# A change to a kernel

A Trainium2 kernel in Tile for eight cores. Each change is traced through the code before it is run; then its result is given, and at the end why.

## The inputs

From the reference program:

~~~python
kernel_name = 'mk_cond_resid_d1_seqx_r2_7c2c72'
_drawn_inputs = setup_float32
def setup_float32(seed: int=0):
    np.random.seed(seed)
    _w = jnp.asarray
    def _rec_inputs():
        import jax
        import jax.numpy as jnp
        _rk = jax.random.key(0)
        x = 7.22e-05 + 1 * jax.random.normal(jax.random.fold_in(_rk, 1), (32, 512, 512), jnp.float32)
        _lenS = 512 - jax.random.randint(jax.random.fold_in(_rk, 7), (32,), 0, max(1, 512 // 4) + 1, jnp.int32)
        _lenS2 = 512 - jax.random.randint(jax.random.fold_in(_rk, 8), (32,), 0, max(1, 512 // 4) + 1, jnp.int32)
        cond_512 = 0.0061147 + 1.02565 * jax.random.normal(jax.random.fold_in(_rk, 11), (32, 256), jnp.float32)
        return (x, cond_512)
    x, cond_512 = _rec_inputs()
    def _L0_cond_setup():
        import jax, jax.numpy as jnp
        import numpy as np
        import math
        HEAD_NUM = 16
        EPS = 1e-08
        def modulated_linear(x, s, aff_w, aff_b, w, b):
            style = s @ aff_w.T + aff_b
            w_mod = w[None, :, :] * style[:, None, :]
            demod = jax.lax.rsqrt(jnp.sum(w_mod * w_mod, axis=2) + EPS)
            w_mod = w_mod * demod[:, :, None]
            return jnp.einsum('bni,boi->bno', x, w_mod) + b
        key = jax.random.key(0)
        ks = jax.random.split(key, 6)
        B, N, F, S = (8, 512, 512, 256)
        return {'x': jax.random.normal(ks[0], (B, N, F), dtype=jnp.float32), 's': jax.random.normal(ks[1], (B, S), dtype=jnp.float32), 'k_aff_w': jax.random.normal(ks[2], (F, S), dtype=jnp.float32) * 0.02, 'k_aff_b': jnp.ones((F,), dtype=jnp.float32), 'k_w': jax.random.normal(ks[3], (F, F), dtype=jnp.float32) * 0.02, 'k_b': jnp.zeros((F,), dtype=jnp.float32), 'o_aff_w': jax.random.normal(ks[4], (F, S), dtype=jnp.float32) * 0.02, 'o_aff_b': jnp.ones((F,), dtype=jnp.float32), 'o_w': jax.random.normal(ks[5], (F, F), dtype=jnp.float32) * 0.02, 'o_b': jnp.zeros((F,), dtype=jnp.float32)}
    _L0_cond_all = _L0_cond_setup()
    _L0_cond_in = {k: v for k, v in _L0_cond_all.items() if k in ('k_aff_w', 'k_aff_b', 'k_w', 'k_b', 'o_aff_w', 'o_aff_b', 'o_w', 'o_b')}
    del _L0_cond_all
    return {'x': x, 'cond_512': cond_512, 'L0_cond_k_aff_w': _L0_cond_in['k_aff_w'], 'L0_cond_k_aff_b': _L0_cond_in['k_aff_b'], 'L0_cond_k_w': _L0_cond_in['k_w'], 'L0_cond_k_b': _L0_cond_in['k_b'], 'L0_cond_o_aff_w': _L0_cond_in['o_aff_w'], 'L0_cond_o_aff_b': _L0_cond_in['o_aff_b'], 'L0_cond_o_w': _L0_cond_in['o_w'], 'L0_cond_o_b': _L0_cond_in['o_b']}
def setup_float32(seed=0):
    import zlib
    import numpy as np
    out = dict(_drawn_inputs(seed))
    spreads = {'L0_cond_k_aff_b': (1.0, 0.2),
     'L0_cond_k_b': (0.0, 0.1),
     'L0_cond_o_aff_b': (1.0, 0.2),
     'L0_cond_o_b': (0.0, 0.1)}
    factors = {}
    for name, (base, spread) in spreads.items():
        noise = np.random.default_rng([zlib.crc32(name.encode()), seed]).standard_normal(out[name].shape)
        drawn = base * np.exp(spread * noise) if base else spread * noise
        out[name] = jnp.asarray(drawn.astype(out[name].dtype))
    for name, factor in factors.items():
        out[name] = (out[name] * factor).astype(out[name].dtype)
    return out
def setup_inputs():
    return {k: jnp.asarray(v).astype(jnp.bfloat16) for k, v in setup_float32(0).items()}
~~~

## The kernel

This version passes the check below. Lines that stand in the diff are not repeated here, as marked.

~~~python
import numpy as np
import ml_dtypes
import concourse.tile as tile
from concourse import mybir, bass
from concourse.kernels.custom_comms.operand import get_peer_info
from concourse.libnrt import ArmIdentity
BF = mybir.dt.bfloat16
F32 = mybir.dt.float32
AL = mybir.AluOpType
AF = mybir.ActivationFunctionType
AX = mybir.AxisListType
# ... lines 12 to 18 stand in the diff
def _rank_pa(arm, r):
    base = arm.logical - arm.logical % 8
    for k in range(128):
        a = ArmIdentity(k, n=128)
        if a.logical == base + r:
            return a.pa
def _consts():
    c = np.zeros((128, 308), np.float32)
    c[:, 0:128] = np.eye(128)
    for k in range(128):
        for m in range(128):
            if k // 32 == m // 32:
                c[k, 128 + m] = 1.0 if k % 2 == m % 2 else 2.0 ** 80
        c[k, 256 + k % 32] = 1.0
    for k in range(128):
        c[k, 304 + (k // 32) % 2] = 1.0
    for ic in range(4):
        c[ic, 288 + ic * 4:288 + ic * 4 + 4] = 1.0
    return c.astype(ml_dtypes.bfloat16)
def kernel(tc, ins, outs):
    nc = tc.nc
    out = outs[0]
    PE, ACT, DVE, POOL, SP = nc.tensor, nc.scalar, nc.vector, nc.gpsimd, nc.sync
    x = ins["x"]
    of = out[:, :, :]
    cdram = nc.inline_tensor(_consts(), name="kconsts")
    mm = PE.matmul
    with (
        tc.sbuf_pool(name="st", bufs=1) as st,
        tc.sbuf_pool(name="db", bufs=1) as db,
        tc.psum_pool(name="ps", bufs=1) as pp,
    ):
        def bank(k):
            return pp.tile([128, 512], F32, name=f"b{k}", tag=f"b{k}")
        def bank16(k):
            return pp.tile([128, 1024], BF, name=f"h{k}", tag=f"b{k}")
        cst = st.tile([128, 308], BF, name="cst")
        sm = db.tile([128, 1024], BF, name="sm", tag="ld")
        cond = sm[0:4, 0:256]
        kb16 = sm[0:16, 256:384].rearrange("p (a b) -> p a b", a=4)
        abk4 = sm[0:4, 384:512]
        identF = sm[:, 512:768].bitcast(F32)
        abo4 = st.tile([4, 128], BF, name="abo4")
        obb = st.tile([128, 512], BF, name="obb")
        X = [st.tile([128, 4, 512], BF, name=f"X{i}") for i in range(2)] + [None, None]
        mk = st.tile([128, 2], F32, name="mk")
        Wk = st.tile([128, 4, 4, 512], BF, name="Wk")
        Wo = st.tile([128, 16, 512], BF, name="Wo")
        condT = st.tile([128, 2, 4], BF, name="condT")
        stk = st.tile([128, 4, 4], F32, name="stk")
        sto = st.tile([128, 4, 4], F32, name="sto")
        stk2 = st.tile([128, 4, 4], BF, name="stk2")
        lnk = st.tile([128, 16], F32, name="lnk")
        dmk = st.tile([128, 4, 4], F32, name="dmk")
        demk = st.tile([128, 16], F32, name="demk")
# ... lines 74 to 90 stand in the diff
            affk = T["affk"] = pk[:, 2048:3072].rearrange("p (a s) -> p a s", a=4)
            ow = T["ow"] = db.tile([128, 4, 512], BF, name="ow", tag="X2")
            ACT.dma_start(out=cst[:], in_=cdram[:, :])
            SP.dma_start(out=cond, in_=ins["cond_512"][:, :])
            SP.dma_start(out=affk, in_=ins["L0_cond_k_aff_w"][:, :].rearrange("(a p) s -> p a s", p=128))
            ACT.dma_start(out=abk4, in_=ins["L0_cond_k_aff_b"][:].rearrange("(a p) -> a p", a=4))
            SP.dma_start(out=kw, in_=ins["L0_cond_k_w"][:, :].rearrange("(a p) s -> p a s", p=128))
            loadx(0)
            ACT.dma_start(out=kb16, in_=ins["L0_cond_k_b"][:].rearrange("(a p) -> a p", a=16).unsqueeze(1).to_broadcast([16, 4, 32]))
            affo = T["affo"] = db.tile([128, 4, 256], BF, name="affo", tag="K", bufs=2)
            SP.dma_start(out=affo[:], in_=ins["L0_cond_o_aff_w"][:, :].rearrange("(a p) s -> p a s", p=128))
            loadx(1)
            SP.dma_start(out=abo4[:], in_=ins["L0_cond_o_aff_b"][:].rearrange("(a p) -> a p", a=4))
            SP.dma_start(out=ow[:], in_=ins["L0_cond_o_w"][:, :].rearrange("(a p) s -> p a s", p=128))
            SP.dma_start(out=obb[:], in_=ins["L0_cond_o_b"][:].unsqueeze(0).to_broadcast([128, 512]))
        def loadx(i):
            if X[i] is None:
                X[i] = db.tile([128, 4, 512], BF, name=f"X{i}", tag=f"X{i}")
            SP.dma_start(out=X[i][:], in_=x[:, i * 128:(i + 1) * 128, :].rearrange("c n f -> n c f"))
        def do_xb(i):
            POOL.tensor_tensor(X[i][:], X[i][:], obb[:].unsqueeze(1).to_broadcast([128, 4, 512]), AL.add)
        def do_xT(i, k=0):
            xT[i] = db.tile([128, 4, 4, 128], BF, name="xT", tag="xT")
            for hf in range(2):
                b = bank16(k + hf)
                for j in range(8):
# ... lines 117 to 123 stand in the diff
        def trans_aff(a, b):
            for sc in range(2):
                for ic in range(4):
                    PE.transpose(b[:, sc * 512 + ic * 128:sc * 512 + ic * 128 + 128], a[:, ic, sc * 128:(sc + 1) * 128], ident)
        def trans_w(w, b, hf):
            for j in range(8):
                ic, oc = 2 * hf + j // 4, j % 4
                PE.transpose(b[:, j * 128:(j + 1) * 128], w[:, oc, ic * 128:(ic + 1) * 128], ident)
        def style(sb, ab, affT):
            mm(sb[:, 0:16], ab, ind, start=True, stop=False, skip_group_check=True)
            for ic in range(4):
                for sc in range(2):
                    mm(sb[:, ic * 4:ic * 4 + 4], affT[:, sc, ic * 128:(ic + 1) * 128], condT[:, sc, :], start=False, stop=(ic == 3 and sc == 1), skip_group_check=True)
        def demod(b, w2, s2, ln, dm):
            for oc in range(4):
                for ic in range(4):
                    mm(b[:, oc * 4:oc * 4 + 4], w2[:, ic, oc * 128:(oc + 1) * 128], s2[:, ic, :], start=(ic == 0), stop=(ic == 3), skip_group_check=True)
            ACT.activation(ln[:], b[:, 0:16], AF.Ln, bias=eps[:])
            ACT.activation(dm[:].rearrange("p a c -> p (a c)"), ln[:], AF.Exp, scale=-0.5)
        def shuffle(b, src, dst):
            bv = b[:, 0:16].rearrange("p (a e) -> p a e", e=4)
            for e in range(4):
                for c in range(4):
                    mm(bv[32 * c:32 * c + 32, :, e], identF[:, 32 * e:32 * e + 32], src[:, :, c], start=True, stop=True, skip_group_check=True)
# ... lines 148 to 154 stand in the diff
                PE.transpose(b[:, sc * 4:sc * 4 + 4], cond[:, sc * 128:(sc + 1) * 128], ident[0:4, 0:4])
            DVE.tensor_copy(condT[:].rearrange("p a c -> p (a c)"), b[:, 0:8])
            b = bank16(5)
            trans_aff(T["affk"], b)
# ... lines 159 to 246 stand in the diff
            for x_ in range(2):
                DVE.tensor_scalar(T["K2"][:, hf * 32:hf * 32 + 32, x_, :], K[i][:, hf * 8:hf * 8 + 8].rearrange("p a q h t -> p (a q) (h t)"), mk[:, x_:x_ + 1], None, op0=AL.mult)
        def do_V(i, k):
            T["Vb"] = []
            for hf in range(2):
                b = bank16(k + hf)
                T["Vb"].append(b)
                for j in range(8):
                    PE.transpose(b[:, j * 128:(j + 1) * 128], K[i][:, hf * 8 + j].rearrange("p q h t -> p (q h t)"), ident)
                src = b[:].rearrange("p (a c d) -> p a c d", a=8, c=4)
                ACT.activation(V2[:, hf * 8:hf * 8 + 8, :, 0, 0:32], src, AF.Copy, scale=mk[:, 0:1])
        def do_V2(i):
            for hf in range(2):
                src = T["Vb"][hf][:].rearrange("p (a c d) -> p a c d", a=8, c=4)
                DVE.tensor_scalar(V2[:, hf * 8:hf * 8 + 8, :, 1, 0:32], src, mk[:, 1:2], None, op0=AL.mult)
        def do_S(i, cp):
            bs = S[i, cp] = [bank(2 * cp), bank(2 * cp + 1)]
            for p in range(16):
                for q in range(4):
                    m = p * 4 + q
                    mm(bs[p // 8][32 * q:32 * q + 32, p % 8 * 64:p % 8 * 64 + 64], K[i][64 * cp:64 * cp + 64, p, q].rearrange("p h t -> p (h t)"),
                       T["K2"][64 * cp:64 * cp + 64, m].rearrange("p x (h t) -> p x t h", t=2), start=(p % 8 == 0), stop=False, skip_group_check=True)
        def do_max(i, cp):
            bs = S[i, cp]
            mx = db.tile([128, 2, 16, 2], F32, name="mx", tag="mx", bufs=2)
            for f in range(2):
# ... lines 273 to 285 stand in the diff
                ACT.activation(E[i][:, cp, f * 8:f * 8 + 8].rearrange("p a x m -> p (a x m)"), b[:], AF.Exp, scale=SCALE)
        def do_AV(i, u):
            hf, qp = u // 2, u % 2
            if u == 0:
                att[i] = db.tile([128, 4, 2, 2, 2, 32, 2], BF, name="att", tag="att")
            at = att[i][:, u]
            bs = [bank(2 * (u % 2)), bank(2 * (u % 2) + 1)]
            for f in range(2):
                bv = bs[f][:, 0:264].rearrange("p (x e d) -> p x e d", x=2, d=33)
                for e in range(4):
                    p = hf * 8 + f * 4 + e
                    for c in range(4):
                        mm(bv[32 * c:32 * c + 32, :, e, :], E[i][64 * qp:64 * qp + 64, c // 2, p, c % 2, :], V2[64 * qp:64 * qp + 64, p, c, :, :], start=True, stop=True, skip_group_check=True)
            rz = db.tile([128, 2, 8], F32, name="rz", tag="rz", bufs=2)
            bz = [bs[f][:, 0:264].rearrange("p (k d) -> p k d", d=33) for f in range(2)]
            for f in range(2):
                DVE.reciprocal(rz[:, f], bz[f][:, :, 32])
            for f in range(2):
# ... lines 304 to 344 stand in the diff
                            n = bin(info.peer_dma_mask).count("1")
# ... lines 346 to 358 stand in the diff
                load()
                POOL.memset(eps[:], 1e-8)
                POOL.tensor_copy(mk[:], cst[:, 304:306])
                for x_ in range(2):
# ... lines 363 to 452 stand in the diff
~~~

## The check

Each version is built for the chip and then run in the instruction-level simulator with its race detector on. The run must end, and the outputs must be finite and agree with the reference within bounds. A version can fail by a data race, a semaphore race, a deadlock, NaN or inf, wrong values, a read of memory that it has not written, or a refusal by the build. The simulator fills memory that was never written with NaN and refuses most reads of bytes that still belong to an earlier tile. Tile gives a tile its slot at its first write; tiles of one tag take their slots in the order in which the code first writes them, while other ready work may be reordered; a deadlock over slots is found when the kernel is built.

## Change 1, to the kernel above

~~~diff
--- before.py
+++ after.py
@@ -12,7 +12,8 @@
 ET = mybir.EngineType
 CORES = ("core_a", "core_b", "hbm")
 NCH = 4
-PIECES = [[(0, 0, 512), (1, 0, 512)]] * 3 + [[(0, 0, 256), (1, 0, 256), (0, 256, 512), (1, 256, 512)]]
+PIECES = [[(c, c + 1, 0, 128, 0, 512) for c in range(4)]] * 3 + [
+    [(2 * cp, 2 * cp + 2, 64 * hf, 64 * hf + 64, 256 * oh, 256 * oh + 256) for hf in range(2) for oh in range(2) for cp in range(2)]]
 SCALE = 1.0 / (32.0 ** 0.5)
 def input_shard_spec():
     return {"x": (CORES, None, None), "cond_512": (CORES, None)}
@@ -74,17 +75,19 @@
         kbT = st.tile([128, 16], F32, name="kbT")
         eps = st.tile([128, 1], F32, name="eps")
         V2 = st.tile([128, 16, 4, 2, 33], BF, name="V2")
-        recv = {}
+        recv, rt = {}, {}
         for i in range(NCH):
             for k in PIECES[i]:
-                recv[i, k] = st.tile([128, 7, 2, k[2] - k[1]], BF, name=f"r{i}_{k[0]}_{k[1]}")
+                if k[2] == 0:
+                    rt[i, k[0], k[4]] = st.tile([128, 7, k[1] - k[0], k[5] - k[4]], BF, name=f"r{i}_{k[0]}_{k[4]}")
+                recv[i, k] = rt[i, k[0], k[4]][k[2]:k[3]]
         ident = cst[:, 0:128]
         Lm = cst[:, 128:256]
         Im = cst[:, 256:288]
         ind = cst[0:4, 288:304]
         xT, K, E, att, attT, S, T = {}, {}, {}, {}, {}, {}, {}
         order = [(i, k) for i in range(NCH) for k in PIECES[i]]
-        souts = [recv[p][:] for p in order]
+        souts = [t[:] for t in rt.values()]
         def load():
             pk = T["pk"] = db.tile([128, 4096], BF, name="pk", tag="K2")
             kw = T["kw"] = pk[:, 0:2048].rearrange("p (a s) -> p a s", a=4)
@@ -117,7 +120,7 @@
                     ic, c = 2 * hf + j // 4, j % 4
                     PE.transpose(b[:, j * 128:(j + 1) * 128], X[i][:, c, ic * 128:(ic + 1) * 128], ident)
                 dst = xT[i][:, 2 * hf:2 * hf + 2, :, :].rearrange("p a c n -> p (a c n)")
-                if hf == 0 or i > 1:
+                if i != 1 or hf == 0:
                     ACT.copy(dst, b[:])
                 else:
                     DVE.tensor_copy(dst, b[:])
@@ -148,7 +151,6 @@
             DVE.tensor_copy(dst[:], b[:, 0:16])
         def prep_k():
             affkT = T["pk"][:, 3072:4096].rearrange("p (a c) -> p a c", a=2)
-            wkT = db.tile([128, 4, 512], BF, name="wkT", tag="E")
             wk2 = T["wk2"] = db.tile([128, 4, 512], BF, name="wk2", tag="attT")
             b = bank16(4)
             for sc in range(2):
@@ -159,88 +161,117 @@
             DVE.tensor_copy(T["pk"][:, 3072:4096], b[:])
             sb = bank(6)
             style(sb, abk4, affkT)
+            wkT = db.tile([128, 4, 512], BF, name="wkT", tag="E")
             w = [bank16(2), bank16(3)]
             for hf in range(2):
                 trans_w(T["kw"], w[hf], hf)
             DVE.tensor_copy(stk[:].rearrange("p a c -> p (a c)"), sb[:, 0:16])
             DVE.tensor_tensor(stk2[:], stk[:], stk[:], AL.mult)
-            ACT.copy(wkT[:, 0:2, :].rearrange("p a n -> p (a n)"), w[0][:])
-            DVE.tensor_copy(wkT[:, 2:4, :].rearrange("p a n -> p (a n)"), w[1][:])
+            DVE.tensor_copy(wkT[:, 0:2, :].rearrange("p a n -> p (a n)"), w[0][:])
+            ACT.copy(wkT[:, 2:4, :].rearrange("p a n -> p (a n)"), w[1][:])
+            def scale(eng, ic, c):
+                if eng is ACT:
+                    ACT.activation(Wk[:, ic, c, :], wkT[:, ic, :], AF.Copy, scale=stk[:, ic, c:c + 1])
+                else:
+                    eng.tensor_scalar(Wk[:, ic, c, :], wkT[:, ic, :], stk[:, ic, c:c + 1], None, op0=AL.mult)
+            scale(POOL, 1, 3)
+            scale(POOL, 3, 3)
+            for ic in range(2):
+                for c in range(4):
+                    if (ic, c) != (1, 3):
+                        scale(DVE, ic, c)
             do_xT(0)
-            ACT.activation(wk2[:, 0:2, :].rearrange("p a n -> p (a n)"), wkT[:, 0:2, :].rearrange("p a n -> p (a n)"), AF.Square)
-            ACT.activation(wk2[:, 2:4, :].rearrange("p a n -> p (a n)"), wkT[:, 2:4, :].rearrange("p a n -> p (a n)"), AF.Square)
-            for ic in (2, 3, 0, 1):
+            ACT.activation(wk2[:].rearrange("p a n -> p (a n)"), wkT[:].rearrange("p a n -> p (a n)"), AF.Square)
+            for ic in (2, 3):
                 for c in range(4):
-                    if (ic, c) in ((0, 3), (2, 3)):
-                        POOL.tensor_scalar(Wk[:, ic, c, :], wkT[:, ic, :], stk[:, ic, c:c + 1], None, op0=AL.mult)
-                    elif (ic, c) in ((1, 3),):
-                        ACT.activation(Wk[:, ic, c, :], wkT[:, ic, :], AF.Copy, scale=stk[:, ic, c:c + 1])
-                    else:
-                        DVE.tensor_scalar(Wk[:, ic, c, :], wkT[:, ic, :], stk[:, ic, c:c + 1], None, op0=AL.mult)
+                    if (ic, c) != (3, 3):
+                        scale(DVE, ic, c)
         def prep_k2():
             b = bank(7)
             demod(b, T["wk2"], stk2, lnk, dmk)
             b = bank(6)
             mm(b[:, 0:16], sm[0:16, 256:384], ident[0:16, 0:16], start=True, stop=True)
             DVE.tensor_copy(kbT[:], b[:, 0:16])
-        def prep_o1():
-            ow = T["ow"]
-            tq = db.tile([128, 2048], BF, name="tq", tag="att")
-            affoT = tq[:, 0:1024].rearrange("p (a c) -> p a c", a=2)
-            sto2 = T["sto2"] = tq[:, 1024:1536].rearrange("p (a b) -> p a b", a=4)
-            wo2 = T["wo2"] = db.tile([128, 4, 512], BF, name="wo2", tag="E")
-            woT = T["woT"] = db.tile([128, 4, 512], BF, name="woT", tag="attT")
+        def prep_o0():
+            tq = T["tq"] = db.tile([128, 2048], BF, name="tq", tag="att")
             b = bank16(4)
             trans_aff(T["affo"], b)
-            DVE.tensor_copy(tq[:, 0:1024], b[:])
-            for hf in range(2):
-                b = bank16(5 + hf)
-                trans_w(ow, b, hf)
-                ACT.activation(wo2[:, 2 * hf:2 * hf + 2, :].rearrange("p a n -> p (a n)"), b[:], AF.Square)
-                DVE.tensor_copy(woT[:, 2 * hf:2 * hf + 2, :].rearrange("p a n -> p (a n)"), b[:])
-            sb = bank(7)
+            ACT.copy(tq[:, 0:1024], b[:])
+        def prep_o1(k):
+            tq = T["tq"]
+            affoT = tq[:, 0:1024].rearrange("p (a c) -> p a c", a=2)
+            T["sto2"] = tq[:, 1024:1536].rearrange("p (a b) -> p a b", a=4)
+            sb = bank(k)
             style(sb, abo4[:], affoT)
             DVE.tensor_copy(sto[:].rearrange("p a c -> p (a c)"), sb[:, 0:16])
             ACT.activation(tq[:, 1024:1536].rearrange("p (a r) -> p a r", r=32), sb[:, 0:16].unsqueeze(2).to_broadcast([128, 16, 32]), AF.Square)
-        def prep_o2():
+            R = T["R"] = db.tile([128, 4, 4, 4, 32], BF, name="R", tag="X3")
+            for ic in range(4):
+                POOL.tensor_tensor(
+                    R[:, ic], ident.rearrange("p (e d) -> p e d", e=4).unsqueeze(2).to_broadcast([128, 4, 4, 32]),
+                    sto[:, ic, :].unsqueeze(1).unsqueeze(3).to_broadcast([128, 4, 4, 32]), AL.mult)
+        def prep_ow(hf, k):
+            if hf == 0:
+                T["wo2"] = db.tile([128, 4, 512], BF, name="wo2", tag="E")
+                T["woT"] = db.tile([128, 4, 512], BF, name="woT", tag="attT")
+            b = bank16(k)
+            trans_w(T["ow"], b, hf)
+            ACT.activation(T["wo2"][:, 2 * hf:2 * hf + 2, :].rearrange("p a n -> p (a n)"), b[:], AF.Square)
+            DVE.tensor_copy(T["woT"][:, 2 * hf:2 * hf + 2, :].rearrange("p a n -> p (a n)"), b[:])
+        def prep_o2(k):
             wo2, sto2 = T["wo2"], T["sto2"]
             ldt = db.tile([128, 512], F32, name="ld", tag="ld")
             ld = T["ld"] = ldt[:]
-            b = bank(4)
+            b = bank(k)
             for ic in range(4):
                 mm(b[:], sto2[:, ic, :], wo2[:, ic, :], start=(ic == 0), stop=(ic == 3))
             ACT.activation(ld, b[:], AF.Ln, bias=eps[:])
             ACT.activation(ld, ld, AF.Exp, scale=-0.5)
-            R = T["R"] = db.tile([128, 4, 4, 4, 32], BF, name="R", tag="X3")
-            for ic in range(4):
-                (POOL if ic % 2 else DVE).tensor_tensor(
-                    R[:, ic], ident.rearrange("p (e d) -> p e d", e=4).unsqueeze(2).to_broadcast([128, 4, 4, 32]),
-                    sto[:, ic, :].unsqueeze(1).unsqueeze(3).to_broadcast([128, 4, 4, 32]), AL.mult)
+        rot = [0]
+        def nb():
+            rot[0] += 1
+            return 4 + (rot[0] - 1) % 4
         def prep_o3(hs):
             ld, R, woT = T["ld"], T["R"], T["woT"]
             for h in hs:
-                b = bank(4 + h % 4)
+                b = bank(nb())
                 mm(b[:], R[:, h // 4, h % 4].rearrange("p c d -> p (c d)"), woT[:, h // 4, :], start=True, stop=True)
                 if h % 2:
                     ACT.copy(Wo[:, h, :], b[:])
                     POOL.tensor_tensor(Wo[:, h, :], Wo[:, h, :], ld, AL.mult)
                 else:
                     DVE.tensor_tensor(Wo[:, h, :], b[:], ld, AL.mult)
-        def do_kx(i, g, k, mid=None):
-            if g == 0:
+        def do_kx(i, gs, ks, mid=None):
+            if gs[0] == 0:
                 K[i] = db.tile([128, 16, 4, 16, 2], BF, name="K", tag="K", bufs=2)
-            b = bank(k)
-            for hh in range(4):
+            for g, k in zip(gs, ks):
+                T["kxb", g] = bank(k)
+            def one(g, hh, ic, st):
                 h = 4 * g + hh
+                b = T["kxb", g]
+                for c in range(4):
+                    mm(b[32 * c:32 * c + 32, hh * 128:hh * 128 + 128], Wk[:, ic, c, h * 32:h * 32 + 32], xT[i][:, ic, c, :], start=st, stop=(ic == 3), skip_group_check=True)
+            if len(gs) > 1:
                 for ic in range(4):
-                    for c in range(4):
-                        mm(b[32 * c:32 * c + 32, hh * 128:hh * 128 + 128], Wk[:, ic, c, h * 32:h * 32 + 32], xT[i][:, ic, c, :], start=(ic == 0), stop=(ic == 3), skip_group_check=True)
-            T["kxb", g] = b
-        def kx_evac(i, g):
+                    for g in gs:
+                        for hh in range(4):
+                            one(g, hh, ic, ic == 0 and hh == 0)
+                    if ic == 2 and mid:
+                        mid()
+            else:
+                for hh in range(4):
+                    for ic in range(4):
+                        one(gs[0], hh, ic, ic == 0)
+        def kx_evac(i, g, hhs=range(4), eng=None):
             b = T["kxb", g]
-            for hh in range(4):
+            for hh in hhs:
                 h = 4 * g + hh
-                ACT.activation(K[i][:, :, :, h, :].rearrange("p e q t -> p t q e"), b[:, hh * 128:hh * 128 + 128].rearrange("p (t q e) -> p t q e", q=4, t=2), AF.Identity, bias=kbT[:, h:h + 1], scale=demk[:, h:h + 1])
+                dst = K[i][:, :, :, h, :].rearrange("p (f k) q t -> p t q f k", f=2)
+                src = b[:, hh * 128:hh * 128 + 128].rearrange("p (f t q k) -> p t q f k", f=2, q=4, t=2)
+                if eng is DVE:
+                    DVE.tensor_scalar(dst, src, demk[:, h:h + 1], kbT[:, h:h + 1], op0=AL.mult, op1=AL.add)
+                else:
+                    ACT.activation(dst, src, AF.Identity, bias=kbT[:, h:h + 1], scale=demk[:, h:h + 1])
         def do_K2(i, hf):
             if hf == 0:
                 T["K2"] = db.tile([128, 64, 2, 32], BF, name="K2", tag="K2")
@@ -273,13 +304,13 @@
                 DVE.tensor_reduce(mx[:, f], bs[f][:].rearrange("p (a t j) -> p a t j", a=16, t=2), AX.X, AL.max, negate=True)
             nm = db.tile([128, 32, 2], BF, name="nm", tag="nm", bufs=2)
             DVE.tensor_scalar(nm[:], mx[:].rearrange("p f a t -> p (f a) t"), -1e-20, None, op0=AL.min)
-            D = S[i, cp, "D"] = db.tile([128, 32, 16, 2], BF, name="D", tag="ld" if cp and i else "D")
+            D = S[i, cp, "D"] = db.tile([128, 32, 16, 2], BF, name="D", tag="ld" if cp and i > 1 else "D")
             DVE.tensor_tensor(D[:], nm[:].unsqueeze(2).to_broadcast([128, 32, 16, 2]),
                               Im.rearrange("p (h t) -> p h t", t=2).unsqueeze(1).to_broadcast([128, 32, 16, 2]), AL.mult)
-        def do_D(i, cp):
-            if cp == 0:
+        def do_D(i, cp, fs=range(2)):
+            if i not in E:
                 E[i] = db.tile([128, 2, 16, 2, 32], BF, name="E", tag="E")
-            for f in range(2):
+            for f in fs:
                 b = S[i, cp][f]
                 D = S[i, cp, "D"][:, f * 16:f * 16 + 16, :, :]
                 mm(b[:], Lm, D.rearrange("p a h t -> p a t h"), start=False, stop=True, skip_group_check=True)
@@ -304,41 +335,44 @@
                 DVE.tensor_tensor(at[:, :, f].rearrange("p x a d b -> p x a b d"),
                                   bz[f][:, :, 0:32].rearrange("p (x a b) d -> p x a b d", b=2, x=2),
                                   rz[:, f, :].rearrange("p (x a b) -> p x a b", b=2, x=2).unsqueeze(4).to_broadcast([128, 2, 2, 2, 32]), AL.mult)
-        def do_T(i):
-            attT[i] = db.tile([128, 16, 2, 64], BF, name="attT", tag="attT" if i < NCH - 1 else "K2")
-            for u in range(4):
+        def do_T(i, us=range(4)):
+            if i not in attT:
+                attT[i] = db.tile([128, 16, 128], BF, name="attT", tag="attT" if i < NCH - 1 else "K2")
+            for u in us:
                 hf, qp = u // 2, u % 2
-                dst = attT[i][:].rearrange("p h t m -> p (h t m)").bitcast(F32).rearrange("p (h t qp x hf k) -> p hf qp x k t h", h=16, t=2, qp=2, x=2, hf=2)[:, hf, qp]
+                dst = attT[i][:].rearrange("p h m -> p (h m)").bitcast(F32).rearrange("p (h hf t qp x k) -> p hf qp x k t h", h=16, t=2, qp=2, x=2, hf=2)[:, hf, qp]
                 DVE.transpose(dst, att[i][:, u].rearrange("p x f a d b -> p (x f a d b)").bitcast(F32))
-        def O_part(i, hs, bs, o0, o1):
+        def O_part(i, hs, bs, p0=0, p1=128, o0=0, o1=512):
             for h in hs:
                 for c in range(4):
-                    lhs = attT[i][32 * c:32 * c + 32, h].rearrange("p t m -> p (t m)")
-                    mm(bs[c][:, 0:o1 - o0], lhs, Wo[32 * c:32 * c + 32, h, o0:o1], start=(h == 0), stop=False, skip_group_check=True)
-        def Y(i, c0, c1, o0, o1):
+                    mm(bs[c][p0:p1, 0:o1 - o0], attT[i][32 * c:32 * c + 32, h, p0:p1], Wo[32 * c:32 * c + 32, h, o0:o1], start=(h == 0), stop=False, skip_group_check=True)
+        def Y(i, c0, c1, p0, p1, o0, o1):
             if i < NCH - 1:
-                return X[i][:, c0:c1, o0:o1]
+                return X[i][:, c0:c1, :]
             if "Y" not in T:
                 T["Y"] = db.tile([128, 2, 4, 256], BF, name="Y", tag="K", bufs=2)
-            return T["Y"][:, o0 // 256, c0:c1, :]
-        def O_res(i, bs, o0, o1):
+            return T["Y"][p0:p1, o0 // 256, c0:c1, :]
+        def O_res(i, bs, p0=0, p1=128, o0=0, o1=512):
             for c in range(4):
-                mm(bs[c][:, 0:o1 - o0], ident, X[i][:, c, o0:o1], start=False, stop=True, skip_group_check=True)
-        def O_evac(i, bs, o0, o1, cs):
-            for c in cs:
-                if i < NCH - 1 or c % 2 == 0:
-                    ACT.copy(Y(i, c, c + 1, o0, o1)[:, 0], bs[c][:, 0:o1 - o0])
-                else:
-                    DVE.tensor_copy(Y(i, c, c + 1, o0, o1)[:, 0], bs[c][:, 0:o1 - o0])
+                mm(bs[c][p0:p1, 0:o1 - o0], ident[:, p0:p1], X[i][:, c, o0:o1], start=False, stop=True, skip_group_check=True)
+        def O_evac(i, bs, p0=0, p1=128, o0=0, o1=512, dv=(1, 3)):
+            for c in range(4):
+                w = 512 if i < NCH - 1 else 256
+                for o in range(o0, o1, w):
+                    dst, src = Y(i, c, c + 1, p0, p1, o, o + w)[:, 0], bs[c][p0:p1, o - o0:o - o0 + w]
+                    if c not in dv:
+                        ACT.copy(dst, src)
+                    else:
+                        DVE.tensor_copy(dst, src)
         def send(cc, i, ks):
             for arm in tc.SwitchCoreId([ET.Pool, ET.SP], n=128):
                 me = arm.logical % 8
                 for k in ks:
-                    src = Y(i, 2 * k[0], 2 * k[0] + 2, k[1], k[2])
+                    src = Y(i, *k)
                     sm = cc.sems[order.index((i, k))]
                     if me:
                         info = get_peer_info(arm.pa, _rank_pa(arm, 0))
-                        cc.remote_dma(recv[i, k][:, me - 1], src, remote_sem=sm, pid=info.peer_pid,
+                        cc.remote_dma(recv[i, k][:, me - 1, :, :], src, remote_sem=sm, pid=info.peer_pid,
                                       routing_id=info.peer_routing_id, dma_engine_mask=info.peer_dma_mask,
                                       local_sem=cc.sems[len(order)])
                         if (i, k) == order[-1]:
@@ -346,13 +380,13 @@
                             cc.wait_inc(cc.sems[len(order)], n * len(order), acquire_for_writing=[X[j][:] for j in range(NCH - 1)] + [T["Y"][:]], block_collective=True)
                     else:
                         if (i, k) == order[0]:
-                            cc.wait_entry_barrier(synchronizes=[recv[order[0]][:]])
-                        dst = of[:, i * 128:(i + 1) * 128, k[1]:k[2]].rearrange("(r c) n f -> n r c f", c=4)
-                        SP.dma_start(out=dst[:, 0, 2 * k[0]:2 * k[0] + 2, :], in_=src)
+                            cc.wait_entry_barrier(synchronizes=[recv[order[0]]])
+                        dst = of[:, i * 128 + k[2]:i * 128 + k[3], k[4]:k[5]].rearrange("(r c) n f -> n r c f", c=4)
+                        SP.dma_start(out=dst[:, 0, k[0]:k[1], :], in_=src)
                         tot = sum(bin(get_peer_info(_rank_pa(arm, r), arm.pa).peer_dma_mask).count("1") for r in range(1, 8))
-                        cc.wait_inc(sm, tot, acquire=[recv[i, k][:]])
-                        for c in range(2):
-                            SP.dma_start(out=dst[:, 1:8, 2 * k[0] + c, :], in_=recv[i, k][:, :, c, :])
+                        cc.wait_inc(sm, tot, acquire=[recv[i, k]])
+                        for c in range(k[0], k[1]):
+                            SP.dma_start(out=dst[:, 1:8, c, :], in_=recv[i, k][:, :, c - k[0], :])
         with tc.collective(replica_groups=[list(range(8))], shared_outs=souts, sems=len(order) + 1) as cc:
             with tc.manual_schedule(engines={ET.PE, ET.Activation, ET.DVE, ET.Pool, ET.SP}):
                 ACT.preload_act_table_set("natural_log_exp_and_others")
@@ -363,90 +397,135 @@
                     POOL.tensor_copy(V2[:, :, :, x_, 32], mk[:, x_:x_ + 1].unsqueeze(2).to_broadcast([128, 16, 4]))
                 POOL.tensor_copy(identF, ident)
                 prep_k()
-                prep_k2()
-                do_kx(0, 0, 4)
+                do_kx(0, (0, 1), (4, 5), prep_k2)
                 shuffle(bank(7), dmk, demk)
                 kx_evac(0, 0)
-                for g in range(1, 4):
-                    do_kx(0, g, 4 + g)
-                    kx_evac(0, g)
+                kx_evac(0, 1, eng=DVE)
+                do_kx(0, (2,), (6,))
+                kx_evac(0, 2)
+                do_kx(0, (3,), (7,))
+                kx_evac(0, 3, (0, 1))
+                kx_evac(0, 3, (2, 3), eng=DVE)
                 do_xb(0)
-                do_xT(1)
                 do_K2(0, 0)
                 do_K2(0, 1)
-                prep_o1()
-                loadx(2)
-                pend = []
+                do_xT(1)
+                prep_o0()
                 for i in range(NCH):
                     nx = i + 1 < NCH
-                    def kx(g):
-                        do_kx(i + 1, g, 4 + g % 2)
-                        kx_evac(i + 1, g)
-                    def O(a, b):
-                        if i:
-                            O_part(i - 1, range(a, b), bs, 0, 512)
-                        else:
-                            prep_o3(range(a, b))
+                    def kx(g, k, d=1):
+                        do_kx(i + d, (g,), (k,))
+                        kx_evac(i + d, g)
                     if nx:
                         do_xb(i + 1)
-                    if i > 1:
-                        O_evac(i - 2, pend, 0, 512, range(4))
-                        send(cc, i - 2, PIECES[i - 2])
-                    if i:
-                        do_T(i - 1)
+                    if i == 2:
+                        O_evac(0, bs, dv=())
+                        send(cc, 0, PIECES[0])
+                        do_T(1)
+                    if i == 3:
+                        do_T(2, (3,))
                     do_S(i, 0)
                     do_max(i, 0)
-                    if nx:
-                        kx(0)
+                    do_V(i, 2)
+                    do_V2(i)
+                    if i == 0:
+                        kx(0, nb())
+                        prep_o1(nb())
+                        prep_ow(0, nb())
+                        prep_ow(1, nb())
+                        loadx(2)
                         do_S(i, 1)
                         do_max(i, 1)
-                        if i == 0:
-                            prep_o2()
-                        do_V(i, 6)
-                        do_V2(i)
-                        kx(1)
+                        kx(1, nb())
+                        prep_o2(nb())
                         do_D(i, 0)
+                        kx(2, nb())
                         do_D(i, 1)
-                        kx(2)
-                        kx(3)
+                        kx(3, nb())
+                        prep_o3(range(0, 2))
                         do_AV(i, 0)
                         do_K2(i + 1, 0)
                         do_AV(i, 1)
                         do_K2(i + 1, 1)
-                        if i + 2 < NCH:
-                            do_xT(i + 2)
-                        bs = [bank(4 + c) for c in range(4)] if i else None
-                        O(0, 8)
+                        do_xT(2, 0)
+                        prep_o3(range(2, 4))
                         do_AV(i, 2)
-                        O(8, 12)
+                        prep_o3(range(4, 6))
                         do_AV(i, 3)
-                        O(12, 16)
-                        if i:
-                            O_res(i - 1, bs, 0, 512)
-                        else:
-                            loadx(3)
-                        pend = bs
-                    else:
-                        do_V(i, 2)
-                        do_V2(i)
-                        bs = [bank(4 + c) for c in range(4)]
-                        O(0, 8)
+                        prep_o3(range(6, 8))
+                    elif i == 1:
+                        kx(0, nb())
+                        prep_o3(range(8, 10))
+                        do_D(i, 0)
                         do_S(i, 1)
                         do_max(i, 1)
-                        O(8, 16)
-                        O_res(i - 1, bs, 0, 512)
+                        prep_o3(range(10, 12))
+                        kx(1, nb())
+                        prep_o3(range(12, 14))
+                        do_D(i, 1)
+                        kx(2, nb())
+                        prep_o3(range(14, 16))
+                        loadx(3)
+                        kx(3, nb())
+                        do_T(0)
+                        do_AV(i, 0)
+                        do_K2(i + 1, 0)
+                        do_AV(i, 1)
+                        do_K2(i + 1, 1)
+                        do_xT(3, 6)
+                        kx(0, 4, 2)
+                        do_AV(i, 2)
+                        kx(1, 5, 2)
+                        do_AV(i, 3)
+                        bs = [bank(k) for k in (6, 7, 4, 5)]
+                        O_part(0, range(16), bs)
+                        O_res(0, bs)
+                    elif i == 2:
+                        bs = [bank(k) for k in (6, 7, 4, 5)]
+                        O_part(1, range(16), bs)
+                        O_res(1, bs)
+                        do_S(i, 1)
                         do_D(i, 0)
-                        O_evac(i - 1, bs, 0, 512, range(4))
+                        do_max(i, 1)
+                        O_evac(1, bs, dv=())
+                        send(cc, 1, PIECES[1])
+                        kx(2, 6)
+                        do_D(i, 1)
+                        kx(3, 7)
+                        do_AV(i, 0)
+                        do_AV(i, 1)
+                        do_K2(i + 1, 0)
+                        do_T(i, (0, 1))
+                        do_AV(i, 2)
+                        do_K2(i + 1, 1)
+                        do_AV(i, 3)
+                        do_T(i, (2,))
+                    else:
+                        bs = [bank(4 + c) for c in range(4)]
+                        O_part(i - 1, range(8), bs)
+                        do_S(i, 1)
+                        do_max(i, 1)
+                        do_D(i, 0)
+                        O_part(i - 1, range(8, 16), bs)
+                        O_res(i - 1, bs)
+                        do_D(i, 1)
+                        O_evac(i - 1, bs)
                         send(cc, i - 1, PIECES[i - 1])
-                        do_D(i, 1)
-                        for u in range(4):
-                            do_AV(i, u)
-                        do_T(i)
+                        do_AV(i, 0)
+                        do_AV(i, 1)
+                        do_T(i, (0, 1))
+                        do_AV(i, 2)
+                        do_AV(i, 3)
+                        do_T(i, (2, 3))
                 i = NCH - 1
-                for half in range(2):
-                    bs = [bank(4 * (1 - half) + c) for c in range(4)]
-                    O_part(i, range(16), bs, half * 256, half * 256 + 256)
-                    O_res(i, bs, half * 256, half * 256 + 256)
-                    for cp in range(2):
-                        O_evac(i, bs, half * 256, half * 256 + 256, (2 * cp, 2 * cp + 1))
-                        send(cc, i, [(cp, half * 256, half * 256 + 256)])
+                bs = [bank(4 + c) for c in range(4)]
+                O_part(i, range(16), bs, 0, 64)
+                O_res(i, bs, 0, 64)
+                O_evac(i, bs, 0, 64)
+                send(cc, i, PIECES[i][0:4])
+                for oh in range(2):
+                    bs = [bank(4 * oh + c) for c in range(4)]
+                    O_part(i, range(16), bs, 64, 128, oh * 256, oh * 256 + 256)
+                    O_res(i, bs, 64, 128, oh * 256, oh * 256 + 256)
+                    O_evac(i, bs, 64, 128, oh * 256, oh * 256 + 256)
+                    send(cc, i, PIECES[i][4 + 2 * oh:6 + 2 * oh])
~~~

### Trace

1. The hunks in order.
- `PIECES`: six-field tuples (c0, c1, p0, p1, o0, o1). Chunks 0-2 have four pieces each, chunk 3 has eight.
- `recv`/`rt`: receive tiles shared by two partition halves; `souts` from `rt`.
- `do_xT`: evacuation engine.
- `prep_k`: `wkT` moved, new `scale`.
- `prep_o0`/`o1`/`ow`/`o2` split, R all on POOL, `nb()` rotating banks 4-7.
- `do_kx` with two groups at once and `mid`; `kx_evac` with a new token order and a DVE form.
- D tag condition `i > 1`; `do_D` and `do_T` with partial ranges; `attT` layout; O functions with partition ranges; `send`.
- Main schedule rewritten.

2. Receive pieces. Chunk 3 order is hf, oh, cp, so indices 0-3 have `k[2] == 0` and create `rt[3, 0|2, 0|256]` of [128,7,2,256]. Indices 4-7 find those keys and take `[64:128]`. In `send`, `Y(3, *k)` gives [64,2,256] and `recv[i, k][:, me - 1, :, :]` gives [64,2,256]. For chunks 0-2 both are [128,1,512]. The output view is [64,8,4,256]: `dst[:, 0, k[0]:k[1], :]` is [64,2,256], and `dst[:, 1:8, c, :]` matches `recv[...][:, :, c - k[0], :]`, [64,7,256]. Total receive bytes are unchanged (two tiles of 2 c become four of 1 c). Shapes close.

3. Semaphores. `order` has 12 + 8 = 20 entries, so 21 are requested, one per piece plus the local one. Sends cover PIECES[0], [1], [2], then [3][0:4], [4:6], [6:8]; each piece goes once and `order[-1]` (hf 1, oh 1, cp 1) goes last. The local wait is `n * len(order)`, matching 20 DMAs. Each `sm` is waited on once for `tot`. The shape gives no reason for a lower engine count. How the collective implements its waits is not printed.

4. `do_kx(0, (0, 1), (4, 5), prep_k2)`. Could `start` wipe a neighbour group? Flag is `ic == 0 and hh == 0`, once per quadrant c per bank. PSUM bits clear over a bank × quadrant, per the Trainium skill's PSUM page; hh 1-3 then find clear bits at ic 0 and overwrite, and later ic accumulate. No later start occurs in banks 4 and 5. `mid` runs after ic 2 and writes banks 7 and 6 only. In the single-group form each hh finishes before the next start. Right.

5. `prep_k` coverage: POOL takes (1,3) and (3,3); DVE takes ic 0,1 without (1,3) and ic 2,3 without (3,3): sixteen blocks. `wkT` and `stk` are SBUF, legal for POOL, and are written above. `wk2` is written by ACT before `mid` reads it.

6. Token order. Old n = (t q e). New source is `"p (f t q k)"` with e = 8f + k, so n = 64f + 32t + 8q + k. `attT` fp32 words are `(h hf t qp x k)` with k = 4, plus the pair bit b: n = (hf t qp x k4 b). With q = (qp x) and p = hf*8 + (k4 b), this is the same map. Hence rows 0-63 need only u = 0, 1 and rows 64-127 u = 2, 3. Does the residual match? `ident` uses natural n, and `attT` columns are natural n. Yes.
The evacuation has four free dims t, q, f, k. In the destination f and k merge (1024 = 8·128), in the source t and q merge (32 = 4·8), so each operand is three steps. The DVE form reads PSUM with two fp32 [P,1] scalars: one tensor from PSUM, same scalar dtype, legal. `demk` and `kbT` are written earlier on DVE.

7. Tag "D", one slot. In i = 0, `do_max(0, 1)` writes the second D before PE reaches `do_D(0, 0)`. Is there a cycle? DVE waits for that PE read. PE before it has `kx(1)` on bank 4 (freed by ACT's `kx(0)` evacuation) and `prep_o2` on bank 5 (freed by DVE's `sto` copy and ACT's square, both earlier than D). `wo2` and `sto2` come from ACT, whose preceding work needs only earlier DVE results. PE reaches `do_D(0, 0)`, and the wait ends.
In i = 1, `do_D(1, 0)` precedes `do_max(1, 1)`, so "D" suffices and `ld` stays alive for `prep_o3(range(14, 16))`. From i = 2 the second D takes "ld", whose readers are finished. In i = 3 the two D tiles have different tags.

8. Other one-slot tags.
- "att": tq is last read in `prep_o1`/`prep_o2`, before AV(0,0). `do_T(0)` precedes AV(1,0); `do_T(1)` precedes AV(2,0); `do_T(2, (3,))` precedes AV(3,0).
- "attT": woT is last read by heads 14, 15 before `do_T(0)`; O_part(0) ends before `do_T(1)`; O_part(1) precedes `do_T(2, (0, 1))`.
- "E": wo2 is read in `prep_o2` before `do_D(0, 0)`; each E follows the prior chunk's AV.
- "X2": ow is read by `prep_ow` before `loadx(2)`. "X3": R is read by head 15 before `loadx(3)`.
- "K", two slots: affo, K0, K1, K2, K3, Y. K3 starts with `kx(0, 4, 2)` in i = 1, taking K1's slot after S(1,·), V(1) and K2(1). Y takes K2's slot, idle by then.
- "K2": each write follows `do_S(i, 1)`; attT[3] follows `do_S(3, 1)`.
No cycle appears.

9. Bias against transpose. xT must see X before `do_xb`. xT(1) is before the loop and xb(1) inside it; `do_xT(2, 0)` in i = 0, xb(2) in i = 1; `do_xT(3, 6)` in i = 1, xb(3) in i = 2. xT(3) follows chunk 2's `kx(3)`, then kx 0 and 1 for chunk 3 run in i = 1 and kx 2 and 3 in i = 2 with d = 1. All groups exist before `do_K2(3, 0)`.

10. PSUM banks. `do_V(i, 2)` uses 2 and 3, read by ACT and by DVE's `do_V2` before `do_S(i, 1)` claims them. xT(2) uses 0 and 1 between AV(0,1) and AV(0,2); xT(3) uses 6 and 7 before `bs` (6,7,4,5). `bs` from i = 1 is evacuated at the start of i = 2 before reassignment.

11. Final part. Rows 0-63 accumulate in banks 4-7 with 512 columns, then rows 64-127 in banks 0-3 and again 4-7 with 256 columns. The row tile c writes bank c only, so two row tiles do not share a bank concurrently, the hazard the Trainium skill's PSUM page names. Output at partition 64 with 64 columns is a legal column position. `O_evac` with w = 256 writes Y for o = 0 and 256 in rows 0-63, and one 256 block per oh in rows 64-127; each piece is written before its send.

12. POOL and SP blocking. On core 0 the waits inside `send` hold SP and POOL. The last POOL compute (`do_xb(3)`, the `prep_o3` products) and `loadx(3)` all stand before `send(cc, 0)`. The senders do not depend on core 0's later work in the printed lines.

13. Weighing. No fault remains. The riskiest new access is the half-row final output reading attT after `do_T(3, ...)`; it closes on the `(h hf t qp x k)` layout agreeing with `(f t q k)` in `kx_evac`. Residual risk lies in the one-slot D wait in i = 0 and the builder's handling of 21 collective semaphores and sliced `acquire` regions. A pass is forecast.

Verdict before the run: it passes the check (chance of passing: 80 in 100).

### Result

The version passed the check.

## Why change 1 passed

A near version deadlocked:

~~~text
concourse.bass_interp.DeadlockException: Deadlock detected!
Tile X3_1805 (needed by I-1806, InstDMACopy from kernel.py::112) is waiting for a slot of tag 'X3' (without tag= or offset=, a tile's tag is its name) of pool 'db' (bufs=1); all of that tag's slots are held by R_783.
Tile D_1552 (needed by I-1553, InstTensorTensor from kernel.py::308) is waiting for a slot of tag 'D' (without tag= or offset=, a tile's tag is its name) of pool 'db' (bufs=1); all of that tag's slots are held by D_1380.
[cut]
~~~

From that version to this one (the hunks that bear on the fault; 6 others are left out):

~~~diff
--- before.py
+++ after.py
@@ -444,20 +443,62 @@
                         do_D(i, 1)
                         kx(3, nb())
+                        prep_o3(range(0, 2))
+                        do_AV(i, 0)
+                        do_K2(i + 1, 0)
+                        do_AV(i, 1)
+                        do_K2(i + 1, 1)
+                        do_xT(2, 0)
+                        prep_o3(range(2, 4))
+                        do_AV(i, 2)
+                        prep_o3(range(4, 6))
+                        do_AV(i, 3)
+                        prep_o3(range(6, 8))
                     elif i == 1:
                         kx(0, nb())
-                        prep_o3(range(4, 6))
+                        prep_o3(range(8, 10))
+                        do_D(i, 0)
                         do_S(i, 1)
                         do_max(i, 1)
-                        prep_o3(range(6, 8))
+                        prep_o3(range(10, 12))
                         kx(1, nb())
-                        prep_o3(range(8, 10))
+                        prep_o3(range(12, 14))
+                        do_D(i, 1)
+                        kx(2, nb())
+                        prep_o3(range(14, 16))
+                        loadx(3)
+                        kx(3, nb())
+                        do_T(0)
+                        do_AV(i, 0)
+                        do_K2(i + 1, 0)
+                        do_AV(i, 1)
+                        do_K2(i + 1, 1)
+                        do_xT(3, 6)
+                        kx(0, 4, 2)
+                        do_AV(i, 2)
+                        kx(1, 5, 2)
+                        do_AV(i, 3)
+                        bs = [bank(k) for k in (6, 7, 4, 5)]
+                        O_part(0, range(16), bs)
+                        O_res(0, bs)
+                    elif i == 2:
+                        bs = [bank(k) for k in (6, 7, 4, 5)]
+                        O_part(1, range(16), bs)
+                        O_res(1, bs)
+                        do_S(i, 1)
                         do_D(i, 0)
-                        kx(2, nb())
-                        prep_o3(range(10, 12))
+                        do_max(i, 1)
+                        O_evac(1, bs, dv=())
+                        send(cc, 1, PIECES[1])
+                        kx(2, 6)
                         do_D(i, 1)
-                        kx(3, nb())
-                        prep_o3(range(12, 16))
-                        loadx(3)
-                        do_T(0)
+                        kx(3, 7)
+                        do_AV(i, 0)
+                        do_AV(i, 1)
+                        do_K2(i + 1, 0)
+                        do_T(i, (0, 1))
+                        do_AV(i, 2)
+                        do_K2(i + 1, 1)
+                        do_AV(i, 3)
+                        do_T(i, (2,))
                     else:
                         bs = [bank(4 + c) for c in range(4)]
~~~

The tightest place is chunk 1's second D tile. `tag="ld" if cp and i > 1 else "D"` leaves both of chunk 1's D tiles in the one slot of "D", so `do_max(1, 1)` on DVE waits until PE has run `do_D(1, 0)`. Here `do_D(i, 0)` stands before `do_S(i, 1)` and `do_max(i, 1)`, so PE needs nothing queued behind that wait.

In the near version `do_max` came first, with `prep_o3(range(6, 8))`, `kx(1, nb())` and `prep_o3(range(8, 10))` between it and `do_D(i, 0)`. `nb()` rotates over four banks, and with head 7, `kx(1, nb())` and head 8 in between, head 9's call is the fourth after head 6's, so head 9 needed head 6's bank again. Head 6's bank is freed by a DVE product that stood after the blocked D write. PE thus stopped at head 9, short of `do_D(1, 0)`. D_1552 waiting for D_1380 fits this. The wait of X3 on R follows, since heads 9 to 15 still had to read R. The part of the message shown does not print the bank part of the cycle; it is the likely closing edge, read from the queue order and from `prep_o3` as printed above.

Chunk 0 keeps `do_max` first safely: only `kx(1)` in bank 4 and `prep_o2` in bank 5 intervene, both freed by earlier work. The deciding rule, slots and queue order, comes from the code and the message.

On a chip. No chip run of this version is shown, and a pass in the simulator leaves that open.

The trace in hindsight. The forecast was right. Step 7 decided it: it compared the one "D" slot with PE's order in chunks 0 and 1, though step 13 ranked the attT layout first.

Step 12 is too wide: "the waits inside `send` hold SP and POOL". Without `block_collective` the `cc.wait_inc` on core 0 here executes nothing and itself holds no engine; core 0's later accesses of the acquired receive buffers wait.

Step 8 is false for chunk 0: "each write follows `do_S(i, 1)`". `do_K2(0, 0)` and `do_K2(0, 1)` run before any `do_S`; they replace pk, whose readers came earlier.

Step 3 left the wait's implementation open; the correction of step 12 supplies it. The pass settles step 13's doubts on the D wait, the 21 semaphores and the sliced `acquire` for the build and the simulator only.

To carry over. When a schedule reorders work around a one-slot tag, list what the reading engine must run before it frees the slot. Check that no bank it needs there is released by an instruction queued behind the blocked write.
